# A change to a kernel

A Trainium2 kernel in Tile for eight cores. Each change is traced through the code before it is run; then its result is given, and at the end why.

## The inputs

From the reference program:

~~~python
kernel_name = 'mk_adaln_d1_jaxref_r8_829cce'
~~~

The reference program's inputs, by name, type and shape, before any split over the cores:

~~~text
L0_attn_x: bfloat16 [2, 512, 256]
L0_attn_Wq: bfloat16 [256, 256]
L0_attn_bq: bfloat16 [256]
L0_attn_Wk: bfloat16 [64, 256]
L0_attn_bk: bfloat16 [64]
L0_attn_Wv: bfloat16 [64, 256]
L0_attn_bv: bfloat16 [64]
L0_attn_Wo: bfloat16 [256, 256]
L0_attn_bo: bfloat16 [256]
L0_ffn_w_gate: bfloat16 [256, 8]
L0_ffn_w1: bfloat16 [8, 256, 1024]
L0_ffn_w2: bfloat16 [8, 1024, 256]
L0_c: bfloat16 [2, 256]
L0_wmod: bfloat16 [256, 1536]
~~~

## The kernel

This version passes the check below.

~~~python
import numpy as np
import ml_dtypes
from concourse import bass, mybir
BF = mybir.dt.bfloat16
F16 = mybir.dt.float16
F32 = mybir.dt.float32
U32 = mybir.dt.uint32
ALU = mybir.AluOpType
ACT = mybir.ActivationFunctionType
AX = mybir.AxisListType
ENG = mybir.EngineType
GROUPS = [list(range(8))]
ALL = ("core_a", "core_b", "hbm")
UNITS = [[0], [1], [2], [3], [4, 5], [6], [7]]
C_ON_DVE = 2
ORDER = (
    "A0 A1 R0 A2 K1 K0 m R1 K2 K3 R2 A3 K4 A4 R3 A5 K5 q K6 N0 A6 R4 T0 K7 R6 A7 C0 R7 A8 n B0 R8 B1 E0 G R5 A9 E1 A10 B2 R9 g A11 E2 B3 N1 R10 T1 E3 A12 w "
    "A13 C1 R11 P3 B4 R13 O0 B5 E4 B6 R12 A14 E5 B7 R14 A15 E6 A16 N2 E7 R15 A17 T2 R17 P7 C2 A18 N3 R16 O1 A19 B8 R18 T3 E8 B9 A20 R19 C3 B10 B11 E9 R20 "
    "A21 A22 E10 R21 B12 E11 A23 B13 R22 E12 B14 R23 P11 E13 A24 E14 A25 N4 R24 T4 O2 A26 C4 B15 R25 A27 E15 B16 Z2 R27 B17 E16 B18 R26 A28 E17 A29 B19 E18 "
    "N5 R29 A30 B20 E19 B21 R30 E20 A31 B22 R28 E21 T5 B23 E22 C5 P19 R31 E23 B24 B25 O4 E24 N6 B26 Z4 Z0 T6 Z1 E25 P23 C6 E26 B27 B28 O5 E27 B29 Z5 P15 "
    "E28 B30 O3 E29 B31 Z3 a E30 P27 b O6 E31 y Z6 P28 P29 P30 P31 Z7 "
)
def input_shard_spec():
    return {
        "L0_attn_x": ("core_a", None, None),
        "L0_c": ("core_a", None),
        "L0_ffn_w1": (ALL, None, None),
        "L0_ffn_w2": (ALL, None, None),
    }
def _tables():
    inv = 1.0 / 10000.0 ** (np.arange(0, 8, 2, dtype=np.float64) / 8)
    ang = np.arange(512, dtype=np.float64)[:, None] * inv[None, :]
    c8 = np.concatenate([np.cos(ang), np.cos(ang)], -1)
    s8 = np.concatenate([-np.sin(ang), np.sin(ang)], -1)
    cs = np.concatenate([c8, s8], -1) * 8.0 ** -0.25
    kt = np.zeros((128, 65), np.float32)
    kt[:, 0:64] = cs.reshape(4, 128, 16).transpose(1, 0, 2).reshape(128, 64)
    kt[1, 64] = kt[4, 64] = -1.0
    own = np.zeros((8, 128, 28), np.float32)
    for r in range(8):
        own[r, :, 0:16] = cs[128 * (r % 4):128 * (r % 4) + 128]
        own[r, :, 16 + r] = 1.0
        own[r, :, 24 + r % 4] = 1.0
    p = np.arange(128)
    ident = np.eye(128)
    upper = (p[:, None] < p[None, :]).astype(np.float32)
    iota1 = np.broadcast_to(np.arange(1, 129), (128, 128))
    return own.reshape(1024, 28), kt, ident.astype(ml_dtypes.bfloat16), np.concatenate([upper, iota1], 1).astype(ml_dtypes.bfloat16)
def kernel(tc, ins, outs):
    nc = tc.nc
    out = outs[0]
    V, S, G, T = nc.vector, nc.scalar, nc.gpsimd, nc.tensor
    own_np, kt_np, id_np, cb_np = _tables()
    own_d = nc.inline_tensor(own_np, "own_tab")
    kt_d = nc.inline_tensor(kt_np, "rope_tab")
    id_d = nc.inline_tensor(id_np, "id_tab")
    cb_d = nc.inline_tensor(cb_np, "bf_tab")
    with tc.tile_pool(name="sb", bufs=1) as sb, tc.tile_pool(name="ps", bufs=1, space=bass.MemoryType.PSUM) as pp:
        def t(name, shape, dt=F32):
            return sb.tile(shape, dt, name=name)
        def pA(shape, dt=F32):
            return pp.tile(shape, dt, name="A", tag="A", bufs=3)
        def pB(shape, dt=F32):
            return pp.tile(shape, dt, name="B", tag="B", bufs=3)
        def pC(shape, dt=F32):
            return pp.tile(shape, dt, name="C", tag="C", bufs=1)
        def pO(shape, dt=F32):
            return pp.tile(shape, dt, name="O", tag="O", bufs=1)
        xa = t("xa", [128, 4, 256], BF)
        wkv = t("wkv", [128, 256], BF)
        wq = t("wq", [128, 2, 256], BF)
        cT = t("cT", [128, 2], BF)
        wm = t("wm", [128, 2, 1536], BF)
        ident = t("ident", [128, 128], BF)
        cb = t("cb", [128, 256], BF)
        ktab = t("ktab", [128, 65])
        owt = t("owt", [128, 28])
        xo = t("xo", [128, 256], BF)
        brow = t("brow", [1, 384], BF)
        bob = t("bob", [128, 256], BF)
        wo = t("wo", [128, 2, 256], BF)
        wg = t("wg", [128, 2, 8], BF)
        w1 = t("w1", [128, 2, 1024], BF)
        w2 = t("w2", [128, 8, 256], BF)
        x = ins["L0_attn_x"]
        nc.sync.dma_start(out=cT[:], in_=ins["L0_c"][0, :].rearrange("(k p) -> p k", p=128))
        nc.sync.dma_start(out=xa[:], in_=x[0, :, :].rearrange("(t p) f -> p t f", p=128))
        nc.sync.dma_start(out=ident[:], in_=id_d[:, :])
        nc.sync.dma_start(out=wm[:, :, 0:512], in_=ins["L0_wmod"][:, 0:512].rearrange("(k p) f -> p k f", p=128))
        nc.sync.dma_start(out=wq[:], in_=ins["L0_attn_Wq"][:, :].rearrange("(k p) f -> p k f", p=128))
        nc.sync.dma_start(out=brow[:, 0:256], in_=ins["L0_attn_bq"].rearrange("(a f) -> a f", a=1))
        nc.sync.dma_start(out=brow[:, 320:384], in_=ins["L0_attn_bv"].rearrange("(a f) -> a f", a=1))
        nc.sync.dma_start(out=ktab[:], in_=kt_d[:, :])
        nc.sync.dma_start(out=wm[:, :, 512:1536], in_=ins["L0_wmod"][:, 512:1536].rearrange("(k p) f -> p k f", p=128))
        nc.sync.dma_start(out=wo[:], in_=ins["L0_attn_Wo"][:, :].rearrange("(k p) f -> p k f", p=128))
        nc.sync.dma_start(out=wg[:], in_=ins["L0_ffn_w_gate"][:, :].rearrange("(k p) e -> p k e", p=128))
        nc.sync.dma_start(out=bob[:], in_=ins["L0_attn_bo"].rearrange("(a f) -> a f", a=1).to_broadcast([128, 256]))
        nc.sync.dma_start(out=cb[:], in_=cb_d[:, :])
        nc.sync.dma_start(out=w1[:], in_=ins["L0_ffn_w1"][0, :, :].rearrange("(k p) f -> p k f", p=128))
        nc.sync.dma_start(out=w2[:], in_=ins["L0_ffn_w2"][0, :, :].rearrange("(k p) f -> p k f", p=128))
        pidg = G.partition_id()
        upper = cb[:, 0:128]
        iota1 = cb[:, 128:256]
        sel = owt[:, 16:24]
        ones = t("ones", [128, 128], BF)
        kb = t("kb", [128, 4, 8, 32], BF)
        qb = t("qb", [128, 4, 8, 32], BF)
        kz = t("kz", [128, 8, 512], BF)
        qB = t("qB", [128, len(UNITS), 512], BF)
        m6 = t("m6", [128, 2, 2, 128], BF)
        R6 = t("R6", [128, 5, 128], BF)
        va = t("va", [128, 4, 8, 17], F16)
        b6 = t("b6", [1, 128], BF)
        mhalf = t("mhalf", [128, 4])
        tiny = t("tiny", [128, 2])
        en = t("en", [128, 2])
        sil = t("sil", [128, 2])
        shl = t("shl", [128, 2, 2], BF)
        st = t("st", [128, 4, 6])
        mv = t("mv", [128, 4, 2])
        ve = t("ve", [128, 4])
        sm = t("sm", [128, 5, 3])
        st4 = t("st4", [128, 4, 3])
        tab = t("tab", [128, 4, 16])
        tabo = t("tabo", [128, 16])
        xT = t("xT", [128, 2, 512], BF)
        xTo = t("xTo", [128, 2, 128], BF)
        mc = t("mc", [128, 2, 2])
        wT = t("wT", [128, 2, 384], BF)
        whl = t("whl", [128, 2, 2, 384], BF)
        w6h = t("w6h", [128, 384], BF)
        w6 = t("w6", [128, 384], BF)
        R6T = t("R6T", [128, 640], BF)
        k1 = t("k1", [128, 4, 8, 8])
        k2 = t("k2", [128, 4, 8, 8])
        q1 = t("q1", [128, 4, 8, 8])
        q2 = t("q2", [128, 4, 8, 8])
        qf = t("qf", [128, 256])
        v32 = t("v32", [128, 4, 64])
        qA = t("qA", [128, 2, 512], BF)
        mr = t("mr", [128, 1024])
        mr4 = mr[:].rearrange("p (a f) -> p a f", a=4)
        def mod_cols(ps, j, col):
            n = 0
            for k in range(2):
                for h in range(2):
                    T.matmul(ps[:, j:j + 1], wm[:, k, col:col + 128], shl[:, k, h:h + 1], start=(n == 0), stop=(n == 3))
                    n += 1
        gab = t("gab", [128, 2, 256])
        sgn = t("sgn", [128, 2, 256])
        r0 = t("r0", [128, 256])
        cb1 = t("cb1", [128, 256], BF)
        sbr = t("sbr", [128, 256], BF)
        woT = t("woT", [128, 2, 256], BF)
        w32 = t("w32", [128, 2, 256])
        wof = t("wof", [128, 2, 2, 256], BF)
        sc = t("sc", [128, 4])
        sbh = t("sbh", [128, 2, 2], BF)
        wgm = t("wgm", [128, 2, 8])
        wgh = t("wgh", [128, 2, 2, 8], BF)
        gcs = t("gcs", [128, 2, 8])
        wpt = pA([128, 512])
        def warm(n, c=4):
            for i in range(n):
                T.matmul(wpt[:, 0:c * 128].rearrange("p (a f) -> p a f", a=c), ones[:], ones[:].unsqueeze(1).to_broadcast([128, c, 128]), start=True, stop=True)
        def clip(a, src):
            G.tensor_scalar(sgn[:, a, :], mr4[:, src, :], 0.0, 0.5, ALU.is_ge, ALU.subtract)
            G.tensor_mul(gab[:, a, :], mr4[:, src, :], sgn[:, a, :])
            G.tensor_scalar(gab[:, a, :], gab[:, a, :], 0.125, 4.0, ALU.max, ALU.mult)
            G.tensor_mul(gab[:, a, :], gab[:, a, :], sgn[:, a, :])
        def mod_rest():
            clip(0, 0)
            for k in range(2):
                G.tensor_mul(w32[:, k, :], woT[:, k, :], gab[:, 0, :])
            G.tensor_copy(wof[:, 0, :, :], w32[:])
            G.tensor_sub(wof[:, 1, :, :], w32[:], wof[:, 0, :, :])
            G.tensor_mul(r0[:], gab[:, 0, :], bob[:])
            G.tensor_add(r0[:], r0[:], xo[:])
            G.tensor_copy(sbr[:], mr4[:, 1, :])
        with tc.manual_schedule(engines={ENG.PE, ENG.DVE, ENG.Activation, ENG.Pool}):
            V.memset(ones[:], 1.0)
            V.memset(m6[:].bitcast(F32), 0.0)
            V.memset(tiny[:], 0.0)
            V.memset(R6[:].bitcast(F32), 0.0)
            V.memset(b6[:], 0.0)
            V.memset(kb[:].bitcast(F32), 0.0)
            V.memset(b6[:, 0:3], 1.0)
            V.memset(qb[:].bitcast(F32), 0.0)
            G.dma_start(out=xo[:], in_=x[0, bass.ds((pidg % 4) * 128, 128), :])
            G.dma_start(out=owt[:], in_=own_d[bass.ds(pidg * 128, 128), :])
            G.memset(mhalf[:], -0.5)
            G.memset(kz[:, 0:4, :].bitcast(F32), 0.0)
            G.memset(kb[:, :, :, 24:25], 1.0)
            G.memset(va[:, :, :, 8:9], 1.0)
            S.activation(tiny[:], tiny[:], ACT.Exp)
            nc.scalar.dma_start(out=wkv[0:64, :], in_=ins["L0_attn_Wk"][:, :])
            S.activation(en[:], cT[:], ACT.Exp, scale=-1.0)
            nc.scalar.dma_start(out=wkv[64:128, :], in_=ins["L0_attn_Wv"][:, :])
            nc.scalar.dma_start(out=brow[:, 256:320], in_=ins["L0_attn_bk"].rearrange("(a f) -> a f", a=1))
            V.tensor_scalar(en[:], en[:], 1.0, None, ALU.add)
            V.reciprocal(en[:], en[:])
            V.tensor_mul(sil[:], cT[:], en[:])
            V.tensor_copy(shl[:, :, 0], sil[:])
            V.tensor_sub(shl[:, :, 1], sil[:], shl[:, :, 0])
            warm(6)
            warm(1, 2)
            xps = pB([128, 2, 4, 128], BF)
            for i in range(4):
                for k in range(2):
                    T.transpose(xps[:, k, i, :], xa[:, i, k * 128:(k + 1) * 128], ident[:])
            S.copy(xT[:], xps[:].rearrange("p k i q -> p k (i q)"))
            warm(1, 2)
            mps = pC([128, 4])
            for j in range(4):
                mod_cols(mps, j, j * 128)
            for i in range(4):
                V.bn_stats(st[:, i, :], xa[:, i, :])
            for i in range(4):
                V.bn_aggr(mv[:, i, :], st[:, i, :])
            V.tensor_scalar(ve[:], mv[:, :, 1], 1e-5, None, ALU.add)
            V.tensor_scalar(sm[:, 0:4, 1], mv[:, :, 0], -1.0, None, ALU.mult)
            V.tensor_copy(mc[:, 0, :], mps[:, 0:2])
            V.tensor_scalar(mc[:, 1, :], mps[:, 2:4], 1.0, None, ALU.add)
            mc6 = mc[:].rearrange("p a k -> p k a").unsqueeze(3).to_broadcast([128, 2, 2, 3])
            def m6v(h):
                return m6[:, h, :, 0:6].rearrange("p k (a r) -> p k a r", a=2)
            V.tensor_copy(m6v(0), mc6)
            V.tensor_sub(m6v(1), mc6, m6v(0))
            wps = pB([128, 2, 384], BF)
            for k in range(2):
                for q in range(2):
                    T.transpose(wps[:, k, q * 128:(q + 1) * 128], wq[:, q, k * 128:(k + 1) * 128], ident[:])
                T.transpose(wps[:, k, 256:384], wkv[:, k * 128:(k + 1) * 128], ident[:])
            ops = pO([128, 2, 128], BF)
            for k in range(2):
                T.transpose(ops[:, k, :], xo[:, k * 128:(k + 1) * 128], ident[:])
            for k in range(2):
                S.copy(wT[:, k, :], wps[:, k, :])
            S.copy(xTo[:], ops[:])
            warm(1, 2)
            w6p = pA([128, 384])
            for k in range(2):
                for h in range(2):
                    T.matmul(w6p[:], m6[:, h, k, :], wT[:, k, :], start=(h == 0 and k == 0), stop=False)
            T.matmul(w6p[:], b6[:], brow[:], start=False, stop=True)
            def whl_hi(cs):
                for k in range(2):
                    V.tensor_scalar(whl[:, 0, k, cs], wT[:, k, cs], mc[:, 1, k:k + 1], None, ALU.mult)
            def whl_lo(cs, ks=(0, 1)):
                for k in ks:
                    V.scalar_tensor_tensor(whl[:, 1, k, cs], wT[:, k, cs], mc[:, 1, k:k + 1], whl[:, 0, k, cs], ALU.mult, ALU.subtract)
            ckv, cq = slice(256, 384), slice(0, 256)
            whl_hi(ckv)
            whl_lo(ckv)
            whl_hi(cq)
            whl_lo(cq, (0,))
            G.tensor_tensor(sm[:, 0:4, 2], ve[:], mhalf[:], ALU.pow)
            G.tensor_tensor(sm[:, 0:4, 0], ve[:], sm[:, 0:4, 2], ALU.mult)
            R6v = R6[:, :, 0:6].rearrange("p t (a r) -> p t a r", a=2)
            for sl in (slice(0, 4), slice(4, 5)):
                if sl.start == 4:
                    G.tensor_tensor(st4[:], sm[:, 0:4, :], owt[:, 24:28].unsqueeze(2).to_broadcast([128, 4, 3]), ALU.mult)
                    G.tensor_tensor(st4[:, 0:2, :], st4[:, 0:2, :], st4[:, 2:4, :], ALU.add)
                    G.tensor_tensor(tab[:], ktab[:, 0:64].rearrange("p (t f) -> p t f", t=4), sm[:, 0:4, 2:3].to_broadcast([128, 4, 16]), ALU.mult)
                    G.tensor_tensor(sm[:, 4, :], st4[:, 0, :], st4[:, 1, :], ALU.add)
                G.tensor_copy(R6v[:, sl, :, 0:2], sm[:, sl, 0:2].unsqueeze(3).to_broadcast([128, sl.stop - sl.start, 2, 2]))
                G.tensor_sub(R6v[:, sl, :, 2], sm[:, sl, 0:2], R6v[:, sl, :, 0])
            G.tensor_tensor(tabo[:], owt[:, 0:16], sm[:, 4, 2:3].to_broadcast([128, 16]), ALU.mult)
            G.memset(kz[:, 4:8, :].bitcast(F32), 0.0)
            S.copy(w6h[:], w6p[:])
            V.scalar_tensor_tensor(w6[:], w6h[:], ktab[:, 64:65], w6p[:], ALU.mult, ALU.add)
            whl_lo(cq, (1,))
            rps = pC([128, 4, 128], BF)
            for i in range(4):
                T.transpose(rps[:, i, :], R6[:, i, :], ident[:])
            S.copy(R6T[:, 0:512], rps[:].rearrange("p t q -> p (t q)"))
            kvp = pB([128, 4, 128])
            qp = pB([128, 256])
            for h in range(2):
                for k in range(2):
                    for i in range(4):
                        T.matmul(kvp[:, i, :], xT[:, k, i * 128:(i + 1) * 128], whl[:, h, k, 256:384], start=(i == 0 and k == 0 and h == 0), stop=False, skip_group_check=True)
            for i in range(4):
                T.matmul(kvp[:, i, :], R6T[:, i * 128:(i + 1) * 128], w6[:, 256:384], start=False, stop=(i == 3), skip_group_check=True)
            rpo = pO([128, 128], BF)
            T.transpose(rpo[:], R6[:, 4, :], ident[:])
            S.copy(R6T[:, 512:640], rpo[:])
            for k in range(2):
                T.matmul(qp[:], xTo[:, k, :], whl[:, 0, k, 0:256], start=(k == 0), stop=False)
            for k in range(2):
                T.matmul(qp[:], xTo[:, k, :], whl[:, 1, k, 0:256], start=False, stop=False)
            T.matmul(qp[:], R6T[:, 512:640], w6[:, 0:256], start=False, stop=True)
            S.copy(qf[:], qp[:])
            wps2 = pC([128, 2, 256], BF)
            for k in range(2):
                for q in range(2):
                    T.transpose(wps2[:, k, q * 128:(q + 1) * 128], wo[:, q, k * 128:(k + 1) * 128], ident[:])
            S.copy(woT[:], wps2[:])
            rp = [pA([128, 512])]
            def mod_rows(c):
                n = 0
                for k in range(2):
                    for h in range(2):
                        T.matmul(rp[c][:], shl[:, k, h:h + 1].to_broadcast([128, 128]), wm[:, k, 512 + c * 512:1024 + c * 512], start=(n == 0), stop=(n == 3))
                        n += 1
            mod_rows(0)
            cps = pC([128, 4])
            for j in range(4):
                mod_cols(cps, j, 768 + j * 128)
            kk = kvp[:, :, 0:64].rearrange("p t (g d) -> p t g d", g=8)
            qv = qp[:].rearrange("p (g i d) -> p i g d", g=8, i=4)
            qfv = qf[:].rearrange("p (g i d) -> p i g d", g=8, i=4)
            def ktb(a, b):
                return tab[:, :, a:b].unsqueeze(2).to_broadcast([128, 4, 8, b - a])
            def qtb(a, b):
                return tabo[:, a:b].unsqueeze(1).unsqueeze(1).to_broadcast([128, 4, 8, b - a])
            G.tensor_tensor(q2[:, :, :, 0:4], qfv[:, :, :, 4:8], qtb(8, 12), ALU.mult)
            G.tensor_tensor(q2[:, :, :, 4:8], qfv[:, :, :, 0:4], qtb(12, 16), ALU.mult)
            V.tensor_tensor(k1[:], kk, ktb(0, 8), ALU.mult)
            V.tensor_tensor(k2[:, :, :, 0:4], kk[:, :, :, 4:8], ktb(8, 12), ALU.mult)
            V.tensor_tensor(k2[:, :, :, 4:8], kk[:, :, :, 0:4], ktb(12, 16), ALU.mult)
            V.tensor_add(k1[:], k1[:], k2[:])
            V.tensor_copy(kb[:, :, :, 0:8], k1[:])
            S.copy(kb[:, :, :, 16:24], k1[:])
            V.tensor_tensor(q1[:], qv, qtb(0, 8), ALU.mult)
            V.tensor_sub(kb[:, :, :, 8:16], k1[:], kb[:, :, :, 0:8])
            h0, h1 = slice(0, 4), slice(4, 8)
            V.tensor_add(q1[:, :, h0, :], q1[:, :, h0, :], q2[:, :, h0, :])
            V.tensor_copy(qb[:, :, h0, 0:8], q1[:, :, h0, :])
            G.tensor_copy(qb[:, :, h0, 8:16], q1[:, :, h0, :])
            V.tensor_sub(qb[:, :, h0, 16:24], q1[:, :, h0, :], qb[:, :, h0, 0:8])
            G.tensor_add(q1[:, :, h1, :], q1[:, :, h1, :], q2[:, :, h1, :])
            G.tensor_copy(qb[:, :, h1, 0:8], q1[:, :, h1, :])
            G.tensor_copy(qb[:, :, h1, 8:16], q1[:, :, h1, :])
            G.tensor_sub(qb[:, :, h1, 16:24], q1[:, :, h1, :], qb[:, :, h1, 0:8])
            def k_transpose(gh):
                for i in range(4):
                    T.transpose(kps[gh][:, i, :], kb[:, i, gh * 4:gh * 4 + 4, :].rearrange("p g f -> p (g f)"), ident[:])
            def k_copy(g):
                j = g % 4
                S.copy(kz[32 * j:32 * j + 32, g, :], kps[g // 4][32 * j:32 * j + 32, :, :].rearrange("p i q -> p (i q)"))
            qps = {}
            def q_transpose(gh):
                qps[gh] = pB([128, 4, 128], BF)
                for i in range(4):
                    T.transpose(qps[gh][:, i, :], qb[:, i, gh * 4:gh * 4 + 4, :].rearrange("p g f -> p (g f)"), ident[:])
            S.copy(sc[:], cps[:])
            S.copy(mr[:, 0:512], rp[0][:])
            kps = [pC([128, 4, 128], BF), pO([128, 4, 128], BF)]
            k_transpose(0)
            q_transpose(0)
            k_transpose(1)
            k_copy(0)
            for i in range(4):
                S.activation(v32[:, i, :], kvp[:, i, 64:128], ACT.Copy, scale=sm[:, i, 2:3])
            for u in range(2):
                G.memset(qB[:, u, :].bitcast(F32), 0.0)
            G.tensor_copy(sbh[:, 0, :], sc[:, 0:2])
            G.tensor_scalar(sc[:, 2:4], sc[:, 2:4], 1.0, None, ALU.add)
            G.tensor_sub(sbh[:, 1, :], sc[:, 0:2], sbh[:, 0, :])
            G.tensor_tensor(wgm[:], wg[:], sc[:, 2:4].unsqueeze(2).to_broadcast([128, 2, 8]), ALU.mult)
            G.tensor_copy(wgh[:, 0, :, :], wgm[:])
            G.tensor_sub(wgh[:, 1, :, :], wgm[:], wgh[:, 0, :, :])
            V.tensor_copy(qA[:, 0, :], qps[0][:].rearrange("p i q -> p (i q)"))
            vv = v32[:].rearrange("p t (g d) -> p t g d", g=8)
            G.tensor_copy(va[:, :, :, 0:8], vv)
            G.tensor_sub(va[:, :, :, 9:17], vv, va[:, :, :, 0:8])
            G.memset(qB[:, 2:, :].bitcast(F32), 0.0)
            mod_rest()
        mx = t("mx", [128, 8, 4])
        at = t("at", [128, 8, 4, 8])
        NU = len(UNITS)
        atiles = [(u, g, i) for u, U in enumerate(UNITS) for g in U for i in range(4)]
        btiles = [(u, g, kt) for u, U in enumerate(UNITS) for g in U for kt in range(4)]
        ahl = t("ahl", [128, 2, 256], BF)
        atf = at[:].rearrange("p g i d -> p (g i d)")
        aT = t("aT", [128, 2, 2, 128], BF)
        tiles = {}
        def e_A(n):
            u, g, i = atiles[n]
            tiles["A", n] = ap = pA([128, 512])
            T.matmul(ap[:], qA[:, g // 4, i * 128:(i + 1) * 128], kz[:, g, :], start=True, stop=True)
        def e_R(n):
            u, g, i = atiles[n]
            V.tensor_reduce(mx[:, g, i:i + 1], tiles["A", n][:], AX.X, ALU.max)
        def e_N(u):
            g0, m = UNITS[u][0], len(UNITS[u])
            V.tensor_scalar(qb[:, :, g0:g0 + m, 24], mx[:, g0:g0 + m, :].rearrange("p g i -> p i g"), -1.0, None, ALU.mult)
        def e_T(u):
            g0, m = UNITS[u][0], len(UNITS[u])
            lo = 32 * (g0 % 4)
            tiles["T", u] = tp = pC([128, 4, 128], BF)
            for i in range(4):
                T.transpose(tp[lo:lo + 32 * m, i, :], qb[:, i, g0:g0 + m, :].rearrange("p g f -> p (g f)"), ident[:])
        def e_C(u):
            lo, hi = 32 * (UNITS[u][0] % 4), 32 * (UNITS[u][-1] % 4) + 32
            (V.tensor_copy if u >= NU - C_ON_DVE else S.copy)(qB[lo:hi, u, :], tiles["T", u][lo:hi, :, :].rearrange("p i q -> p (i q)"))
        def e_B(n):
            u, g, kt = btiles[n]
            tiles["B", n] = bp = pB([128, 512])
            T.matmul(bp[:], kz[:, g, kt * 128:(kt + 1) * 128], qB[:, u, :], start=True, stop=True)
        def e_E(n):
            u, g, kt = btiles[n]
            if kt == 0:
                tiles["P", g] = sb.tile([128, 4, 4, 128], F16, name="P", tag="P", bufs=3)
            S.activation(tiles["P", g][:, kt, :, :].rearrange("p i q -> p (i q)"), tiles["B", n][:], ACT.Exp)
        def e_P(n):
            u, g, kt = btiles[n]
            if g < 7:
                tiles["O", g] = pO([128, 4, 17])
                for i in range(4):
                    for kt in range(4):
                        T.matmul(tiles["O", g][:, i, :], tiles["P", g][:, kt, i, :], va[:, kt, g, :], start=(kt == 0), stop=(kt == 3))
                return
            if kt == 0:
                tiles["O", g] = pO([128, 4, 17])
            for i in range(4):
                T.matmul(tiles["O", g][:, i, :], tiles["P", g][:, kt, i, :], va[:, kt, g, :], start=(kt == 0 and i == 0), stop=(kt == 3 and i == 3), skip_group_check=True)
        def e_O(g):
            tiles["S", g] = sb.tile([128, 4, 17], F32, name="oS", tag="oS", bufs=8)
            S.copy(tiles["S", g][:], tiles["O", g][:])
        def e_Z(g):
            rc = sb.tile([128, 4], F32, name="rc", tag="rc", bufs=3)
            ol = sb.tile([128, 4, 8], F32, name="ol", tag="ol", bufs=3)
            if g < 7:
                oS = tiles["S", g]
                G.tensor_tensor(ol[:], oS[:, :, 0:8], oS[:, :, 9:17], ALU.add)
                V.reciprocal(rc[:], oS[:, :, 8])
                G.tensor_tensor(at[:, g, :, :], ol[:], rc[:].unsqueeze(2).to_broadcast([128, 4, 8]), ALU.mult)
            else:
                op = tiles["O", g]
                V.tensor_copy(ol[:], op[:, :, 9:17])
                V.reciprocal(rc[:], op[:, :, 8])
                V.tensor_tensor(ol[:], op[:, :, 0:8], ol[:], ALU.add)
                rcb = rc[:].unsqueeze(2).to_broadcast([128, 4, 8])
                V.tensor_tensor(at[:, g, :, :], ol[:], rcb, ALU.mult)
                V.tensor_tensor(ahl[:, 0, 224:256].rearrange("p (i d) -> p i d", i=4), ol[:], rcb, ALU.mult)
                V.tensor_sub(ahl[:, 1, 224:256], atf[:, 224:256], ahl[:, 0, 224:256])
            if g == 3 or g == 6:
                cs = slice(0, 128) if g == 3 else slice(128, 224)
                G.tensor_copy(ahl[:, 0, cs], atf[:, cs])
                G.tensor_sub(ahl[:, 1, cs], atf[:, cs], ahl[:, 0, cs])
        def e_q2(_):
            V.tensor_copy(qA[:, 1, :], qps[1][:].rearrange("p i q -> p (i q)"))
        def e_K(g):
            if g:
                k_copy(g)
        def e_m(_):
            rp.append(pB([128, 512]))
            mod_rows(1)
        def e_m2(_):
            S.copy(mr[:, 512:1024], rp[1][:])
            G.tensor_scalar(cb1[:], mr4[:, 2, :], 1.0, None, ALU.add)
            clip(1, 3)
        def e_G(_):
            tiles["G"] = gps = pC([128, 2, 8])
            n = 0
            for h in range(2):
                for k in range(2):
                    T.matmul(gps[:, 0, :], ones[:], wgh[:, h, k, :], start=(n == 0), stop=(n == 3))
                    n += 1
            n = 0
            for h in range(2):
                for k in range(2):
                    T.matmul(gps[:, 1, :], sbh[:, h, k:k + 1].to_broadcast([128, 128]), wg[:, k, :], start=(n == 0), stop=(n == 3))
                    n += 1
        def e_G2(_):
            S.copy(gcs[:], tiles["G"][:])
        def a_transpose(k):
            tiles["a", k] = tps = pC([128, 2, 128], BF)
            for h in range(2):
                T.transpose(tps[:, h, :], ahl[:, h, k * 128:(k + 1) * 128], ident[:])
        def e_a2(_):
            S.copy(aT[:, :, 0, :], tiles["a", 0][:])
        def out_proj(k):
            for h, hw in ((0, 0), (0, 1), (1, 0)):
                T.matmul(tiles["y"][:], aT[:, h, k, :], wof[:, hw, k, :], start=(k == 0 and h == 0 and hw == 0), stop=(k == 1 and h == 1))
        def e_Y(_):
            tiles["y"] = pA([128, 256])
            out_proj(0)
        emit = {"A": e_A, "R": e_R, "N": e_N, "T": e_T, "C": e_C, "B": e_B, "E": e_E, "P": e_P, "O": e_O, "Z": e_Z, "K": e_K, "q": lambda _: q_transpose(1), "w": e_q2, "m": e_m, "n": e_m2, "G": e_G, "g": e_G2, "a": lambda _: a_transpose(0), "b": e_a2, "y": e_Y}
        with tc.manual_schedule(engines={ENG.PE, ENG.DVE, ENG.Activation}):
            for task in ORDER.split():
                emit[task[0]](int(task[1:] or 0))
        a_transpose(1)
        V.tensor_copy(aT[:, :, 1, :], tiles["a", 1][:])
        out_proj(1)
        yp = tiles["y"]
        x1 = t("x1", [128, 256])
        V.tensor_tensor(x1[:], yp[:], r0[:], ALU.add)
        st2 = t("st2", [128, 6])
        mv2 = t("mv2", [128, 2])
        rs2 = t("rs2", [128, 1])
        V.bn_stats(st2[:], x1[:])
        V.bn_aggr(mv2[:], st2[:])
        V.tensor_scalar(rs2[:], mv2[:, 1:2], 1e-5, None, ALU.add)
        G.tensor_tensor(rs2[:], rs2[:], mhalf[:, 0:1], ALU.pow)
        xhl = t("xhl", [128, 2, 256], BF)
        S.copy(xhl[:, 0, :], x1[:])
        V.tensor_sub(xhl[:, 1, :], x1[:], xhl[:, 0, :])
        x1T = t("x1T", [128, 2, 2, 128], BF)
        for h in range(2):
            tps = pB([128, 2, 128], BF)
            for k in range(2):
                T.transpose(tps[:, k, :], xhl[:, h, k * 128:(k + 1) * 128], ident[:])
            (S.copy if h == 0 else V.tensor_copy)(x1T[:, h, :, :], tps[:])
        lp = pO([128, 8])
        n = 0
        for h, hw in ((0, 0), (0, 1), (1, 0)):
            for k in range(2):
                T.matmul(lp[:], x1T[:, h, k, :], wgh[:, hw, k, :], start=(n == 0), stop=(n == 5))
                n += 1
        pay = t("pay", [128, 264], BF)
        y2 = t("y2", [128, 256])
        nmean = t("nmean", [128, 1])
        lg = t("lg", [128, 8])
        m8 = t("m8", [128, 8])
        ix = t("ix", [128, 8], U32)
        ixf = t("ixf", [128, 1])
        with tc.manual_schedule(engines={ENG.DVE}):
            V.tensor_scalar(nmean[:], mv2[:, 0:1], -1.0, None, ALU.mult)
            V.tensor_tensor(y2[:], x1[:], cb1[:], ALU.mult)
            V.scalar_tensor_tensor(y2[:], cb1[:], nmean[:], y2[:], ALU.mult, ALU.add)
            V.scalar_tensor_tensor(lg[:], gcs[:, 0, :], nmean[:], lp[:], ALU.mult, ALU.add)
            V.scalar_tensor_tensor(lg[:], lg[:], rs2[:], gcs[:, 1, :], ALU.mult, ALU.add)
            V.max(m8[:], lg[:])
            V.scalar_tensor_tensor(pay[:, 0:256], y2[:], rs2[:], sbr[:], ALU.mult, ALU.add)
            V.max_index(ix[:], m8[:], lg[:])
            V.tensor_scalar(ixf[:], ix[:, 0:1], 1.0, None, ALU.add)
            V.tensor_scalar(pay[:, 256:264], iota1[:, 0:8], ixf[:], None, ALU.is_equal)
        nm = t("nm", [128, 1])
        gs = t("gs", [128, 1])
        ge = t("ge", [128, 8])
        V.tensor_scalar(nm[:], m8[:, 0:1], -1.0, None, ALU.mult)
        S.activation(ge[:], lg[:], ACT.Exp, bias=nm[:], accum_out=gs[:])
        S.activation(tiny[:], ge[:, 0:2], ACT.Gelu_apprx_tanh)
        V.reciprocal(gs[:], gs[:])
        gg = t("gg", [128, 256])
        V.tensor_scalar(gg[:], gab[:, 1, :], gs[:], None, ALU.mult)
        every = t("every", [128, 8, 264], BF)
        eo = t("eo", [128, 256], BF)
        eoa = t("eoa", [128, 8, 256], BF)
        fin = t("fin", [128, 256], BF)
        fina = t("fina", [128, 8, 256], BF)
        with tc.collective(replica_groups=GROUPS, shared_outs=[every[:], eoa[:], fina[:]], sems=3) as cc:
            s0, s1, s2 = cc.sems
            inc = cc.remote_dma_broadcast_einops(every[:], pay[:], remote_sem=s0, repeat="R p f -> S p R f")
            cc.wait_inc(s0, inc, acquire=[every[:]])
            man = tc.manual_schedule(engines={ENG.PE, ENG.DVE})
            man.__enter__()
            wpt2 = pA([128, 256])
            def warm2(n):
                for i in range(n):
                    T.matmul(wpt2[:], ones[:, 0:128], pay[:, 0:256], start=True, stop=True)
            warm2(16)
            ohs = t("ohs", [128, 8, 8])
            V.tensor_tensor(ohs[:], every[:, :, 256:264], sel.unsqueeze(1).to_broadcast([128, 8, 8]), ALU.mult)
            oh = every[:, :, 256:264]
            pos = pC([128, 8, 8])
            for r in range(7):
                nr = 7 - r
                T.matmul(pos[:, r + 1:8, :], ones[:, 0:128], every[:, r, 256:264].unsqueeze(1).to_broadcast([128, nr, 8]), start=(r == 0), stop=False, skip_group_check=True)
            T.matmul(pos[:], upper, oh, start=False, stop=True, skip_group_check=True)
            t2 = t("t2", [128, 8, 8])
            V.scalar_tensor_tensor(t2[:], pos[:], 1.0, ohs[:], ALU.add, ALU.mult)
            px = t("px", [128, 8])
            V.tensor_reduce(px[:], t2[:], AX.X, ALU.add)
            D = t("D", [128, 8, 128], BF)
            warm2(6)
            for r in range(8):
                V.tensor_scalar(D[:, r, :], iota1, px[:, r:r + 1], None, ALU.is_equal)
            t1 = t("t1", [128, 8, 8])
            V.scalar_tensor_tensor(t1[:], pos[:], 1.0, oh, ALU.add, ALU.mult)
            xdT = t("xdT", [128, 2, 128], BF)
            xd = [pA([128, 128]), pA([128, 128])]
            for r in range(8):
                for k in range(2):
                    T.matmul(xd[k][:], every[:, r, k * 128:(k + 1) * 128], D[:, r, :], start=(r == 0), stop=(r == 7))
            for k in range(2):
                (V.tensor_copy if k == 0 else S.copy)(xdT[:, k, :], xd[k][:])
            t3 = t("t3", [128, 8, 8])
            G.tensor_tensor(t3[:], t1[:].rearrange("p r e -> p e r"), sel.unsqueeze(1).to_broadcast([128, 8, 8]), ALU.mult)
            po8 = t("po8", [128, 8])
            V.tensor_reduce(po8[:], t3[:], AX.X, ALU.add)
            D2 = t("D2", [128, 8, 128], BF)
            for e in range(8):
                V.tensor_scalar(D2[:, e, :], iota1, po8[:, e:e + 1], None, ALU.is_equal)
            hT = t("hT", [128, 8, 128], BF)
            ep = pO([128, 256])
            for c in range(4):
                hp = pB([128, 2, 128])
                for f in range(2):
                    fb = c * 2 + f
                    for k in range(2):
                        T.matmul(hp[:, f, :], w1[:, k, fb * 128:(fb + 1) * 128], xdT[:, k, :], start=(k == 0), stop=(k == 1))
                S.activation(hT[:, c * 2:c * 2 + 2, :], hp[:], ACT.Gelu_apprx_tanh)
            for f in range(8):
                T.matmul(ep[:], hT[:, f, :], w2[:, f, :], start=(f == 0), stop=(f == 7))
            dps = pB([128, 8, 128], BF)
            for e in range(8):
                T.transpose(dps[:, e, :], D2[:, e, :], ident[:])
            V.tensor_copy(eo[:], ep[:])
            CW = t("CW", [128, 8, 128], BF)
            V.tensor_copy(CW[:], dps[:])
            man.__exit__(None, None, None)
            inc = cc.remote_dma_broadcast_einops(eoa[:], eo[:], remote_sem=s1, repeat="R p f -> S p R f")
            cc.wait_inc(s1, inc, acquire=[eoa[:]])
            fp = pO([128, 256])
            for e in range(8):
                T.matmul(fp[:], CW[:, e, :], eoa[:, e, :], start=(e == 0), stop=(e == 7))
            f1 = t("f1", [128, 256])
            V.tensor_tensor(f1[:], fp[:], gg[:], ALU.mult)
            V.tensor_tensor(fin[:], f1[:], x1[:], ALU.add)
            inc = cc.remote_dma_broadcast_einops(fina[:], fin[:], remote_sem=s2, repeat="R p f -> S p R f")
            cc.wait_inc(s2, inc, acquire=[fina[:]])
        nc.sync.dma_start(out=out[:, :, :].rearrange("b (t p) f -> p (b t) f", p=128), in_=fina[:])
~~~

## The check

Each version is built for the chip and then run in the instruction-level simulator with its race detector on. The run must end, and the outputs must be finite and agree with the reference within bounds. A version can fail by a data race, a semaphore race, a deadlock, NaN or inf, wrong values, a read of memory that it has not written, or a refusal by the build. The simulator fills memory that was never written with NaN and refuses most reads of bytes that still belong to an earlier tile. Tile gives a tile its slot at its first write; tiles of one tag take their slots in the order in which the code first writes them, while other ready work may be reordered; a deadlock over slots is found when the kernel is built. The race detector takes semaphore waits and drains, with what follows from them, as order. Queue order serves between TensorE's matmuls and transposes, except in the row-tile case below; on another engine it does not order a compute instruction's write after an earlier compute instruction's read, whatever the distance. It also counts as data races, when nothing orders them, two engines on one PSUM bank and 32-partition quadrant, reads included; two matmuls from different row tiles of one tiling mode into one bank and quadrant; and two Pool instructions in which different Q7 cores both read or both write the same 16 partitions, the cores being counted from each operand's start partition. A wait on an engine's compute instruction covers its earlier compute instructions. Most reads of SBUF or PSUM bytes last written under another tensor's name are refused, padding included.

## Change 1, to the kernel above

~~~diff
--- before.py
+++ after.py
@@ -14,11 +14,11 @@
 UNITS = [[0], [1], [2], [3], [4, 5], [6], [7]]
 C_ON_DVE = 2
 ORDER = (
-    "A0 A1 R0 A2 K1 K0 m R1 K2 K3 R2 A3 K4 A4 R3 A5 K5 q K6 N0 A6 R4 T0 K7 R6 A7 C0 R7 A8 n B0 R8 B1 E0 G R5 A9 E1 A10 B2 R9 g A11 E2 B3 N1 R10 T1 E3 A12 w "
-    "A13 C1 R11 P3 B4 R13 O0 B5 E4 B6 R12 A14 E5 B7 R14 A15 E6 A16 N2 E7 R15 A17 T2 R17 P7 C2 A18 N3 R16 O1 A19 B8 R18 T3 E8 B9 A20 R19 C3 B10 B11 E9 R20 "
-    "A21 A22 E10 R21 B12 E11 A23 B13 R22 E12 B14 R23 P11 E13 A24 E14 A25 N4 R24 T4 O2 A26 C4 B15 R25 A27 E15 B16 Z2 R27 B17 E16 B18 R26 A28 E17 A29 B19 E18 "
-    "N5 R29 A30 B20 E19 B21 R30 E20 A31 B22 R28 E21 T5 B23 E22 C5 P19 R31 E23 B24 B25 O4 E24 N6 B26 Z4 Z0 T6 Z1 E25 P23 C6 E26 B27 B28 O5 E27 B29 Z5 P15 "
-    "E28 B30 O3 E29 B31 Z3 a E30 P27 b O6 E31 y Z6 P28 P29 P30 P31 Z7 "
+    "K1 K0 A0 A1 R0 K2 A2 m K3 R1 K4 R2 A3 K5 A4 R3 n A5 q K6 N0 A6 R4 T0 K7 R6 C0 A7 R7 G A8 g R5 B0 B1 E0 A9 w A10 N1 E1 R9 T1 B2 R8 C1 B3 A11 E2 R10 B4 "
+    "A12 E3 B5 R11 A13 E4 P3 R12 E5 A14 N2 B6 O0 R13 T2 E6 A15 R14 B7 C2 A16 R15 A17 E7 B8 R16 B9 E8 A18 N3 P7 R17 E9 A19 O1 R18 T3 A20 C3 B10 R19 A21 E10 "
+    "B11 R20 B12 E11 B13 R21 A22 E12 B14 R22 A23 E13 B15 P11 R23 E14 A24 E15 A25 N4 R24 T4 O2 A26 C4 P15 R25 A27 R26 O3 B16 B17 E16 R27 B18 A28 E17 A29 N5 "
+    "R28 B19 E18 T5 B20 E19 Z0 C5 B21 E20 A30 R29 B22 E21 R30 B23 A31 E22 B24 Z1 Z2 R31 P19 E23 B25 E24 B26 N6 Z3 T6 O4 E25 Z4 B27 C6 P23 E26 B28 E27 B29 a "
+    "O5 E28 B30 Z5 P27 b B31 O6 y E29 Z6 P28 d0 E30 d1 E31 P29 P30 d2 P31 Z7 "
 )
 def input_shard_spec():
     return {
@@ -73,6 +73,7 @@
         wm = t("wm", [128, 2, 1536], BF)
         ident = t("ident", [128, 128], BF)
         cb = t("cb", [128, 256], BF)
+        boc = t("boc", [128, 2], BF)
         ktab = t("ktab", [128, 65])
         owt = t("owt", [128, 28])
         xo = t("xo", [128, 256], BF)
@@ -95,6 +96,7 @@
         nc.sync.dma_start(out=wo[:], in_=ins["L0_attn_Wo"][:, :].rearrange("(k p) f -> p k f", p=128))
         nc.sync.dma_start(out=wg[:], in_=ins["L0_ffn_w_gate"][:, :].rearrange("(k p) e -> p k e", p=128))
         nc.sync.dma_start(out=bob[:], in_=ins["L0_attn_bo"].rearrange("(a f) -> a f", a=1).to_broadcast([128, 256]))
+        nc.sync.dma_start(out=boc[:], in_=ins["L0_attn_bo"].rearrange("(k p) -> p k", p=128))
         nc.sync.dma_start(out=cb[:], in_=cb_d[:, :])
         nc.sync.dma_start(out=w1[:], in_=ins["L0_ffn_w1"][0, :, :].rearrange("(k p) f -> p k f", p=128))
         nc.sync.dma_start(out=w2[:], in_=ins["L0_ffn_w2"][0, :, :].rearrange("(k p) f -> p k f", p=128))
@@ -154,11 +156,15 @@
         woT = t("woT", [128, 2, 256], BF)
         w32 = t("w32", [128, 2, 256])
         wof = t("wof", [128, 2, 2, 256], BF)
-        sc = t("sc", [128, 4])
+        sc = t("sc", [128, 6])
+        sgc = t("sgc", [128, 2])
+        wgg = t("wgg", [128, 2, 8])
+        wgl = t("wgl", [128, 2, 2, 8], BF)
+        wch = t("wch", [128, 2, 2, 8], BF)
         sbh = t("sbh", [128, 2, 2], BF)
         wgm = t("wgm", [128, 2, 8])
         wgh = t("wgh", [128, 2, 2, 8], BF)
-        gcs = t("gcs", [128, 2, 8])
+        gcs = t("gcs", [128, 4, 8])
         wpt = pA([128, 512])
         def warm(n, c=4):
             for i in range(n):
@@ -304,9 +310,9 @@
                         T.matmul(rp[c][:], shl[:, k, h:h + 1].to_broadcast([128, 128]), wm[:, k, 512 + c * 512:1024 + c * 512], start=(n == 0), stop=(n == 3))
                         n += 1
             mod_rows(0)
-            cps = pC([128, 4])
-            for j in range(4):
-                mod_cols(cps, j, 768 + j * 128)
+            cps = pC([128, 6])
+            for j in range(6):
+                mod_cols(cps, j, 512 + j * 128)
             kk = kvp[:, :, 0:64].rearrange("p t (g d) -> p t g d", g=8)
             qv = qp[:].rearrange("p (g i d) -> p i g d", g=8, i=4)
             qfv = qf[:].rearrange("p (g i d) -> p i g d", g=8, i=4)
@@ -355,10 +361,17 @@
                 S.activation(v32[:, i, :], kvp[:, i, 64:128], ACT.Copy, scale=sm[:, i, 2:3])
             for u in range(2):
                 G.memset(qB[:, u, :].bitcast(F32), 0.0)
-            G.tensor_copy(sbh[:, 0, :], sc[:, 0:2])
-            G.tensor_scalar(sc[:, 2:4], sc[:, 2:4], 1.0, None, ALU.add)
-            G.tensor_sub(sbh[:, 1, :], sc[:, 0:2], sbh[:, 0, :])
-            G.tensor_tensor(wgm[:], wg[:], sc[:, 2:4].unsqueeze(2).to_broadcast([128, 2, 8]), ALU.mult)
+            G.tensor_copy(sbh[:, 0, :], sc[:, 2:4])
+            G.tensor_scalar(sc[:, 4:6], sc[:, 4:6], 1.0, None, ALU.add)
+            G.tensor_sub(sbh[:, 1, :], sc[:, 2:4], sbh[:, 0, :])
+            G.tensor_tensor(wgm[:], wg[:], sc[:, 4:6].unsqueeze(2).to_broadcast([128, 2, 8]), ALU.mult)
+            G.tensor_scalar(sgc[:], sc[:, 0:2], 0.0, 0.5, ALU.is_ge, ALU.subtract)
+            G.tensor_mul(sc[:, 0:2], sc[:, 0:2], sgc[:])
+            G.tensor_scalar(sc[:, 0:2], sc[:, 0:2], 0.125, 4.0, ALU.max, ALU.mult)
+            G.tensor_mul(sc[:, 0:2], sc[:, 0:2], sgc[:])
+            G.tensor_tensor(wgg[:], wgm[:], sc[:, 0:2].unsqueeze(2).to_broadcast([128, 2, 8]), ALU.mult)
+            G.tensor_copy(wgl[:, 0, :, :], wgg[:])
+            G.tensor_sub(wgl[:, 1, :, :], wgg[:], wgl[:, 0, :, :])
             G.tensor_copy(wgh[:, 0, :, :], wgm[:])
             G.tensor_sub(wgh[:, 1, :, :], wgm[:], wgh[:, 0, :, :])
             V.tensor_copy(qA[:, 0, :], qps[0][:].rearrange("p i q -> p (i q)"))
@@ -413,9 +426,11 @@
                         T.matmul(tiles["O", g][:, i, :], tiles["P", g][:, kt, i, :], va[:, kt, g, :], start=(kt == 0), stop=(kt == 3))
                 return
             if kt == 0:
-                tiles["O", g] = pO([128, 4, 17])
-            for i in range(4):
-                T.matmul(tiles["O", g][:, i, :], tiles["P", g][:, kt, i, :], va[:, kt, g, :], start=(kt == 0 and i == 0), stop=(kt == 3 and i == 3), skip_group_check=True)
+                tiles["O", g] = pO([128, 4, 9])
+            for i in range(4):
+                p = tiles["P", g][:, kt, i, :]
+                T.matmul(tiles["O", g][:, i, :], p, va[:, kt, g, 0:9], start=(kt == 0 and i == 0), stop=False, skip_group_check=True)
+                T.matmul(tiles["O", g][:, i, 0:8], p, va[:, kt, g, 9:17], start=False, stop=(kt == 3 and i == 3), skip_group_check=True)
         def e_O(g):
             tiles["S", g] = sb.tile([128, 4, 17], F32, name="oS", tag="oS", bufs=8)
             S.copy(tiles["S", g][:], tiles["O", g][:])
@@ -429,12 +444,10 @@
                 G.tensor_tensor(at[:, g, :, :], ol[:], rc[:].unsqueeze(2).to_broadcast([128, 4, 8]), ALU.mult)
             else:
                 op = tiles["O", g]
-                V.tensor_copy(ol[:], op[:, :, 9:17])
                 V.reciprocal(rc[:], op[:, :, 8])
-                V.tensor_tensor(ol[:], op[:, :, 0:8], ol[:], ALU.add)
                 rcb = rc[:].unsqueeze(2).to_broadcast([128, 4, 8])
-                V.tensor_tensor(at[:, g, :, :], ol[:], rcb, ALU.mult)
-                V.tensor_tensor(ahl[:, 0, 224:256].rearrange("p (i d) -> p i d", i=4), ol[:], rcb, ALU.mult)
+                V.tensor_tensor(ahl[:, 0, 224:256].rearrange("p (i d) -> p i d", i=4), op[:, :, 0:8], rcb, ALU.mult)
+                V.tensor_tensor(at[:, g, :, :], op[:, :, 0:8], rcb, ALU.mult)
                 V.tensor_sub(ahl[:, 1, 224:256], atf[:, 224:256], ahl[:, 0, 224:256])
             if g == 3 or g == 6:
                 cs = slice(0, 128) if g == 3 else slice(128, 224)
@@ -453,80 +466,85 @@
             G.tensor_scalar(cb1[:], mr4[:, 2, :], 1.0, None, ALU.add)
             clip(1, 3)
         def e_G(_):
-            tiles["G"] = gps = pC([128, 2, 8])
-            n = 0
-            for h in range(2):
-                for k in range(2):
-                    T.matmul(gps[:, 0, :], ones[:], wgh[:, h, k, :], start=(n == 0), stop=(n == 3))
-                    n += 1
-            n = 0
-            for h in range(2):
-                for k in range(2):
-                    T.matmul(gps[:, 1, :], sbh[:, h, k:k + 1].to_broadcast([128, 128]), wg[:, k, :], start=(n == 0), stop=(n == 3))
-                    n += 1
+            tiles["G"] = gps = pC([128, 4, 8])
+            def group(j, pairs):
+                for n, (lhs, rhs) in enumerate(pairs):
+                    T.matmul(gps[:, j, :], lhs, rhs, start=(n == 0), stop=(n == 3))
+            hk = [(h, k) for h in range(2) for k in range(2)]
+            group(0, [(ones[:], wgh[:, h, k, :]) for h, k in hk])
+            group(1, [(sbh[:, h, k:k + 1].to_broadcast([128, 128]), wg[:, k, :]) for h, k in hk])
+            for j in range(2):
+                group(2 + j, [(wo[:, q, j * 128:(j + 1) * 128], wgl[:, h, q, :]) for h, q in hk])
         def e_G2(_):
             S.copy(gcs[:], tiles["G"][:])
+            G.tensor_copy(wch[:, 0, :, :], gcs[:, 2:4, :])
+            G.tensor_sub(wch[:, 1, :, :], gcs[:, 2:4, :], wch[:, 0, :, :])
         def a_transpose(k):
             tiles["a", k] = tps = pC([128, 2, 128], BF)
             for h in range(2):
                 T.transpose(tps[:, h, :], ahl[:, h, k * 128:(k + 1) * 128], ident[:])
         def e_a2(_):
             S.copy(aT[:, :, 0, :], tiles["a", 0][:])
-        def out_proj(k):
+        def out_proj(k, hs=(0, 1)):
             for h, hw in ((0, 0), (0, 1), (1, 0)):
-                T.matmul(tiles["y"][:], aT[:, h, k, :], wof[:, hw, k, :], start=(k == 0 and h == 0 and hw == 0), stop=(k == 1 and h == 1))
+                if h in hs:
+                    T.matmul(tiles["y"][:], aT[:, h, k, :], wof[:, hw, k, :], start=(k == 0 and h == 0 and hw == 0), stop=(k == 1 and h == 1))
+            for h, hw in ((0, 0), (0, 1), (1, 0)):
+                if h in hs:
+                    T.matmul(tiles["l"][:], aT[:, h, k, :], wch[:, hw, k, :], start=False, stop=(k == 1 and h == 1))
         def e_Y(_):
+            tiles["l"] = pA([128, 8])
+            hk = [(h, k) for h in range(2) for k in range(2)]
+            for n, (h, k) in enumerate(hk):
+                T.matmul(tiles["l"][:], xTo[:, k, :], wgh[:, h, k, :], start=(n == 0), stop=False)
+            for h, k in hk:
+                T.matmul(tiles["l"][:], boc[:, k:k + 1].to_broadcast([128, 128]), wgl[:, h, k, :], start=False, stop=False)
             tiles["y"] = pA([128, 256])
             out_proj(0)
-        emit = {"A": e_A, "R": e_R, "N": e_N, "T": e_T, "C": e_C, "B": e_B, "E": e_E, "P": e_P, "O": e_O, "Z": e_Z, "K": e_K, "q": lambda _: q_transpose(1), "w": e_q2, "m": e_m, "n": e_m2, "G": e_G, "g": e_G2, "a": lambda _: a_transpose(0), "b": e_a2, "y": e_Y}
+        def e_d(n):
+            if "d" not in tiles:
+                tiles["d"] = pA([128, 512])
+            for _ in range(2):
+                T.matmul(tiles["d"][:], ones[:], kz[:, 7, :], start=True, stop=True)
+        emit = {"A": e_A, "R": e_R, "N": e_N, "T": e_T, "C": e_C, "B": e_B, "E": e_E, "P": e_P, "O": e_O, "Z": e_Z, "K": e_K, "q": lambda _: q_transpose(1), "w": e_q2, "m": e_m, "n": e_m2, "G": e_G, "g": e_G2, "a": lambda _: a_transpose(0), "b": e_a2, "y": e_Y, "d": e_d}
         with tc.manual_schedule(engines={ENG.PE, ENG.DVE, ENG.Activation}):
             for task in ORDER.split():
                 emit[task[0]](int(task[1:] or 0))
-        a_transpose(1)
-        V.tensor_copy(aT[:, :, 1, :], tiles["a", 1][:])
-        out_proj(1)
+        at2 = [pC([128, 128], BF), pB([128, 128], BF)]
+        for h in range(2):
+            T.transpose(at2[h][:], ahl[:, h, 128:256], ident[:])
+            (S.copy if h == 0 else V.tensor_copy)(aT[:, h, 1, :], at2[h][:])
+            out_proj(1, (h,))
         yp = tiles["y"]
         x1 = t("x1", [128, 256])
         V.tensor_tensor(x1[:], yp[:], r0[:], ALU.add)
         st2 = t("st2", [128, 6])
         mv2 = t("mv2", [128, 2])
         rs2 = t("rs2", [128, 1])
-        V.bn_stats(st2[:], x1[:])
-        V.bn_aggr(mv2[:], st2[:])
-        V.tensor_scalar(rs2[:], mv2[:, 1:2], 1e-5, None, ALU.add)
-        G.tensor_tensor(rs2[:], rs2[:], mhalf[:, 0:1], ALU.pow)
-        xhl = t("xhl", [128, 2, 256], BF)
-        S.copy(xhl[:, 0, :], x1[:])
-        V.tensor_sub(xhl[:, 1, :], x1[:], xhl[:, 0, :])
-        x1T = t("x1T", [128, 2, 2, 128], BF)
-        for h in range(2):
-            tps = pB([128, 2, 128], BF)
-            for k in range(2):
-                T.transpose(tps[:, k, :], xhl[:, h, k * 128:(k + 1) * 128], ident[:])
-            (S.copy if h == 0 else V.tensor_copy)(x1T[:, h, :, :], tps[:])
-        lp = pO([128, 8])
-        n = 0
-        for h, hw in ((0, 0), (0, 1), (1, 0)):
-            for k in range(2):
-                T.matmul(lp[:], x1T[:, h, k, :], wgh[:, hw, k, :], start=(n == 0), stop=(n == 5))
-                n += 1
         pay = t("pay", [128, 264], BF)
-        y2 = t("y2", [128, 256])
+        z = t("z", [128, 256], BF)
+        zc = t("zc", [128, 256], BF)
         nmean = t("nmean", [128, 1])
+        nmr = t("nmr", [128, 1])
         lg = t("lg", [128, 8])
         m8 = t("m8", [128, 8])
         ix = t("ix", [128, 8], U32)
         ixf = t("ixf", [128, 1])
         with tc.manual_schedule(engines={ENG.DVE}):
+            V.bn_stats(st2[:], x1[:])
+            V.bn_aggr(mv2[:], st2[:])
+            V.tensor_scalar(rs2[:], mv2[:, 1:2], 1e-5, None, ALU.add)
+            G.tensor_tensor(rs2[:], rs2[:], mhalf[:, 0:1], ALU.pow)
             V.tensor_scalar(nmean[:], mv2[:, 0:1], -1.0, None, ALU.mult)
-            V.tensor_tensor(y2[:], x1[:], cb1[:], ALU.mult)
-            V.scalar_tensor_tensor(y2[:], cb1[:], nmean[:], y2[:], ALU.mult, ALU.add)
-            V.scalar_tensor_tensor(lg[:], gcs[:, 0, :], nmean[:], lp[:], ALU.mult, ALU.add)
+            V.scalar_tensor_tensor(lg[:], gcs[:, 0, :], nmean[:], tiles["l"][:], ALU.mult, ALU.add)
+            V.tensor_mul(nmr[:], nmean[:], rs2[:])
+            S.activation(z[:], x1[:], ACT.Identity, bias=nmr[:], scale=rs2[:])
             V.scalar_tensor_tensor(lg[:], lg[:], rs2[:], gcs[:, 1, :], ALU.mult, ALU.add)
             V.max(m8[:], lg[:])
-            V.scalar_tensor_tensor(pay[:, 0:256], y2[:], rs2[:], sbr[:], ALU.mult, ALU.add)
             V.max_index(ix[:], m8[:], lg[:])
+            V.tensor_mul(zc[:], z[:], cb1[:])
             V.tensor_scalar(ixf[:], ix[:, 0:1], 1.0, None, ALU.add)
+            V.tensor_add(pay[:, 0:256], zc[:], sbr[:])
             V.tensor_scalar(pay[:, 256:264], iota1[:, 0:8], ixf[:], None, ALU.is_equal)
         nm = t("nm", [128, 1])
         gs = t("gs", [128, 1])
~~~

### Trace

**Step 1. The hunks.**
- `ORDER` is rewritten; `d0 d1 d2` are new. Tags A(3), B(3), C(1), O(1), P(3), rc/ol(3).
- `boc` [128,2] BF and its sync DMA.
- `sc` grows to 6; `sgc`, `wgg`, `wgl`, `wch` are new; `gcs` is [128,4,8].
- `cps` has 6 columns from column 512.
- Pool: `sc` indices move; a clip chain makes `wgl`.
- `e_P`, g=7: O tile [128,4,9], two matmuls per (kt,i).
- `e_Z`, g=7: `ol` is unused; products are read from PSUM.
- `e_G`: four groups; `e_G2`: `wch`.
- `out_proj`, `e_Y`: logits accumulate in `tiles["l"]`; `e_d` adds filler matmuls.
- The tail: split `at2`; `xhl`, `x1T`, `lp` and `y2` are gone; `z`, `zc`, `nmr` come in.

**Step 2. ORDER, tag A.** Does any new A tile need a slot whose release lies behind it? Start: A0 A1 R0 A2 gives two live tiles, then R1 R2 A3 A4 R3. Then A5 A6 R4 R6 A7 R7 A8 R5: at A8 only A5 and A8 are live. A8, A9 and A10 make three; R9 and R8 precede A11. Middle: R19 A21 R20 R21 A22 R22 A23, at most two live. End: A30 R29 R30 A31 R31, then `y`. At `y` every A tile has been read, so `l`, `y` and `d` fill exactly three slots. `d` has only PE accessors, and `wpt2` can follow it; `xd` follows the reads of `l` and `y`. No cycle.

**Step 3. Tag B.** `kvp`, `qp` and `qps[0]` have their last reads before the loop. `m` takes one slot and `n` reads it before `q`. At B1 the live tiles are `qps[1]`, B0, B1: three. E0, `w` and E1 precede B2. Later, B8 B9 follow E7 and B16 B17 E16 B18 keeps two. End: E28 B30 B31 leaves B29, B30, B31 live, three; E29, E30, E31 follow. This count closes at the limit.

**Step 4. Tags C, O, P.** C: `kps[0]` is drained by `k_copy(0)` and K1..K3 before T0; then C0, G, g, T1, C1, T2, C2, T3, C3, T4, C4, T5, C5, T6, C6, a, b, `at2[0]`. Each read precedes the next allocation. O: K4..K7 drain `kps[1]` before P3; then P3 O0 P7 O1 P11 O2 P15 O3 P19 O4 P23 O5 P27 O6 P28. P: E12 needs P3, E16 P7, E20 P11, E24 P15, E28 P19; each stands earlier in the string. No slot waits on a later instruction of its own engine.

**Step 5. Data order.** Does each N follow all its maxima? N1 follows R4 R6 R7 R5; N2 follows R9 R8 R10 R11; N4 follows R16..R23; N5 follows R27; N6 follows R31. C4 precedes B16, C5 B24, C6 B28. `w` precedes A16, the first use of `qA[:, 1]`. P28 follows E28 and E29; P29 to P31 follow E31. `a` follows Z0, Z1, Z2, Z3, so `ahl` columns 0:128 are filled. The tail reads 128:256, filled by Z6 (128:224, after Z4 and Z5) and Z7 (224:256). Every producer stands first, so dependency tracking sees it.

**Step 6. Column indices.** `mod_cols(cps, j, 512 + j * 128)` gives gate in 0:2, shift in 2:4, scale in 4:6. The rows agree: `clip(0, 0)` uses columns 512:768, `sbr` 768:1024, `cb1` 1024:1280. `sbh` now reads 2:4 and `wgm` 4:6. The clip on a value of -0.1: sign -0.5, product 0.05, max 0.125, times 4 is 0.5, times -0.5 is -0.25. That is `clip`'s own arithmetic. `S.copy(sc[:], cps[:])` fills all six columns.

**Step 7. Is `wch` the right product?** `woT[c, f]` is `wo` at row f, column c, so f is the stored row. Group 2+j has lhsT `wo[:, q, j*128:...]`, contracting f = q*128+p against `wgl[:, h, q, :]`, giving rows c = j*128+m. `wch[:, hw, k, :]` therefore pairs with `aT[:, h, k, :]`. The groups share one bank, each with `start` at n=0, but they run one after another. The Trainium skill's page on PSUM says `first_mm` clears bits, not data, so completed groups survive.

**Step 8. The `l` accumulation.** `xTo` with both halves of `wgh` gives xo's part; `boc` broadcast with `wgl` gives gate·bo; `out_proj` adds the attention part. The sum is (r0 + y)·wgm, what `x1T` computed. `start` is true once, at n=0; `y` lies in another bank. Stop falls at k=1, h=1, which holds one term, (1,0). The split call takes (0,0) and (0,1) with h=0, then (1,0) with h=1: nothing is lost. The hi/lo split drops only the lo·lo term, so expert choice should hold.

**Step 9. O7's bits.** The (kt=0, i=0) matmul sets columns 0:9 with `start`; the next, over 0:8, finds bits set and adds the low part. For i=1 the bits are clear, so it overwrites, then adds. Column 8 receives only the ones column, `va[..., 8]`. The DVE products take one PSUM input each, which the skill allows. `ol` for g=7 is never written and so takes no slot.

**Step 10. The tail.** `z` is x1·rs2 − mean·rs2, with `nmr` made after the Pool `pow`; both pointer operands are [128,1] fp32. The skill lists identity among the cheap functions in every table set. DVE order: `nmean`, `lg`, `nmr`, then `zc` after `z`; ACT waits on `nmr` only, so no cycle. `z` and `zc` are bf16, adding two roundings to a payload already bf16, a few thousandths at most. The exact bounds are not printed. `pay` is fully written: 0:256 and 256:264.

**Step 11. Remaining accesses.** `e_d` reads `ones` and `kz[:, 7, :]`, set by memset and K7. `boc` is loaded as `cT` is, with no cast if bo is bf16, as the `bob` load implies. Pool touches only SBUF (`gcs`, `sc`, `wch`), starting at partition 0. Removed `lp` and `y2` are not named later. SBUF growth is small and more than offset by the removed tiles.

**Step 12. Weighing.** No fault was found. The riskiest new access is the shared accumulation in `tiles["l"]`, held open across `y`, `d` and the tail; `tiles["l"] = pA([128, 8])`, a bank of its own with one `start`, closes it. What remains is the added bf16 rounding in `z` and `zc`. The forecast is a pass.

Verdict before the run: it passes the check (chance of passing: 88 in 100).

### Result

The version passed the check.

## Why change 1 passed

A near version read memory that it had not written, or went out of bounds:

~~~text
concourse.bass_interp.WorkerFailure: Worker process crashed during simulation: 1 (exit code 1), 2 (exit code 1), 3 (exit code 1), 4 (exit code 1), 5 (exit code 1), 6 (exit code 1), 7 (exit code 1), 8 (exit code 1)
Worker 1 raised RuntimeError: Attempt to read data for sbuf tensor at_452 (id: 78) accessed memory that's partially uninitialized
(The other workers' errors are in this exception's `raised`, and on stderr.)
~~~

From that version to this one:

~~~diff
--- before.py
+++ after.py
@@ -15,9 +15,9 @@
 C_ON_DVE = 2
 ORDER = (
-    "K1 K0 A0 A1 R0 K2 A2 m R2 R1 A3 A4 K3 R3 A5 K4 q N0 A6 R5 K5 T0 K6 w A7 R6 C0 K7 R7 G A8 g B0 R4 n B1 A9 E0 N1 A10 R8 E1 T1 B2 R10 C1 B3 A11 E2 R9 A12 "
-    "B4 E3 R12 B5 E4 A13 B6 R11 E5 A14 P3 R13 E6 A15 O0 N2 B7 R14 A16 E7 T2 R15 A17 C2 P7 R16 A18 O1 B8 R17 B9 E8 A19 N3 R18 A20 E9 T3 R20 B10 C3 B11 A21 "
-    "R19 E10 A22 B12 E11 R21 B13 A23 E12 R22 B14 E13 A24 R23 B15 E14 A25 P11 E15 N4 R25 T4 O2 A26 R24 C4 P15 A27 R26 O3 B16 B17 R27 E16 A28 B18 E17 Z3 B19 "
-    "N5 R28 T5 E18 B20 C5 A29 E19 B21 R29 E20 B22 A30 E21 A31 R30 B23 E22 B24 E23 R31 B25 P19 E24 N6 B26 E25 T6 B27 O4 E26 C6 P23 Z1 Z4 E27 Z2 B28 B29 O5 "
-    "E28 Z5 P27 Z0 E29 B30 B31 O6 E30 Z6 P28 P29 E31 P30 a P31 b d2 Z7 y d0 d1 "
+    "K1 K0 A0 A1 R0 K2 A2 m K3 R1 K4 R2 A3 K5 A4 R3 n A5 q K6 N0 A6 R4 T0 K7 R6 C0 A7 R7 G A8 g R5 B0 B1 E0 A9 w A10 N1 E1 R9 T1 B2 R8 C1 B3 A11 E2 R10 B4 "
+    "A12 E3 B5 R11 A13 E4 P3 R12 E5 A14 N2 B6 O0 R13 T2 E6 A15 R14 B7 C2 A16 R15 A17 E7 B8 R16 B9 E8 A18 N3 P7 R17 E9 A19 O1 R18 T3 A20 C3 B10 R19 A21 E10 "
+    "B11 R20 B12 E11 B13 R21 A22 E12 B14 R22 A23 E13 B15 P11 R23 E14 A24 E15 A25 N4 R24 T4 O2 A26 C4 P15 R25 A27 R26 O3 B16 B17 E16 R27 B18 A28 E17 A29 N5 "
+    "R28 B19 E18 T5 B20 E19 Z0 C5 B21 E20 A30 R29 B22 E21 R30 B23 A31 E22 B24 Z1 Z2 R31 P19 E23 B25 E24 B26 N6 Z3 T6 O4 E25 Z4 B27 C6 P23 E26 B28 E27 B29 a "
+    "O5 E28 B30 Z5 P27 b B31 O6 y E29 Z6 P28 d0 E30 d1 E31 P29 P30 d2 P31 Z7 "
 )
 def input_shard_spec():
~~~

What the near version broke is the Z sequence in `ORDER`. `e_Z(3)` does more than its own group: `if g == 3 or g == 6` copies `atf[:, 0:128]`, which is `at` for g = 0 to 3. So Z0, Z1 and Z2 must be emitted before Z3. The new string has "Z0 C5 B21", then "Z1 Z2 R31", then "N6 Z3"; Z4 and Z5 likewise stand before Z6, whose copy takes 128:224.

The near version had "E17 Z3 B19" while Z1, Z2 and Z0 came later ("P23 Z1", "E27 Z2", "P27 Z0"). Its Z3 wrote only columns 96:128 and then copied all of 0:128. Columns 0:96 had no writer yet. That fits "sbuf tensor at_452" and "partially uninitialized"; the message does not name the reading instruction, but the other reads of `at`, in Z6 (128:224, after Z4 and Z5) and Z7 (its own 224:256), have their writers ahead of them in that string too, which leaves Z3's. The only differing lines are the `ORDER` string.

The rule comes from the message and the code: a read emitted ahead of its writer has nothing to wait for, so dependency tracking does not repair the order.

On a chip. No chip run of this version is shown, and a pass in the simulator leaves that open.

The trace in hindsight. Step 5 decided it, but its reason for columns 0:128 is too weak: "`a` follows Z0, Z1, Z2, Z3" is equally true of the near version, which failed. What matters is that Z0, Z1 and Z2 precede Z3. For Z6 the step did make the right test.

Step 10, "ACT waits on `nmr` only": `z` also reads `x1` and `rs2`; both come earlier, so there is still no cycle. Its "a few thousandths at most" was a guess with unprinted bounds; the result settles that the check accepts the error.

Step 12 named `tiles["l"]` as riskiest; the near run points to the Z order. The slot counts in steps 2, 3 and 4 recount correctly, and the pass settles them.

To carry over. When a task string is reordered, check each task's whole read range against the tasks emitted before it. A task that gathers several groups, as Z3 and Z6 do here, needs every contributing group ahead of it, not merely ahead of the final consumer.
